# A change to a kernel

A Trainium2 kernel in Tile. Each change is traced through the code before it is run; then its result is given, and at the end why.

## The inputs

From the reference program:

~~~python
kernel_name = 'mk_flamingo_gated_d1_seqx_r4_439fe1'
~~~

The reference program's inputs, by name, type and shape:

~~~text
x: float32 [8, 256, 512]
ctx_2048: float32 [8, 256, 512]
g_xattn: float32 [1]
g_ffn: float32 [1]
L0_xattn_Wq: float32 [1024, 512]
L0_xattn_Wk: float32 [512, 128]
L0_xattn_Wv: float32 [512, 128]
L0_xattn_Wsk: float32 [512, 128]
L0_xattn_Wsv: float32 [512, 128]
L0_xattn_Wo: float32 [512, 512]
L0_ffn_w_router: float32 [512, 128]
L0_ffn_w_gate: float32 [512, 2048]
L0_ffn_w_up: float32 [512, 2048]
L0_ffn_w_down: float32 [256, 512]
L0_ffn_amplitudes: float32 [128, 8, 2]
L0_ffn_expert_scale: float32 [128]
L0_ffn_shared_w_gate: float32 [512, 512]
L0_ffn_shared_w_up: float32 [512, 512]
L0_ffn_shared_w_down: float32 [512, 512]
~~~

## The kernel

This version passes the check below.

~~~python
from contextlib import ExitStack
from math import prod
import concourse.bass as bass
import concourse.tile as tile
from concourse import mybir
from concourse._compat import with_exitstack
from concourse.masks import make_identity
F32 = mybir.dt.float32
I32 = mybir.dt.int32
AF = mybir.ActivationFunctionType
ALU = mybir.AluOpType
AX = mybir.AxisListType
P = 128
B, T, HID = 8, 256, 512
NT = T // P
NC = HID // P
H, HK, D = 32, 8, 16
G = H // HK
NPAIR = HK // 2
Q = 32
NB = T // Q
NW = 3
WIN = 64
COLS = 2 * NW * Q
NK, I = 8, 256
E, TOPK = 128, 4
SI = 512
NSI = SI // P
LN_EPS, EPS = 1e-5, 1e-8
MASKED = 1e32
@with_exitstack
def gated_block(
    ctx: ExitStack,
    tc: tile.TileContext,
    x: bass.AP,
    context_t: bass.AP,
    g_xattn: bass.AP,
    g_ffn: bass.AP,
    wq: bass.AP,
    wk: bass.AP,
    wv: bass.AP,
    wsk: bass.AP,
    wsv: bass.AP,
    wo: bass.AP,
    w_router: bass.AP,
    w_gate: bass.AP,
    w_up: bass.AP,
    w_down: bass.AP,
    amplitudes: bass.AP,
    expert_scale: bass.AP,
    sw_gate: bass.AP,
    sw_up: bass.AP,
    sw_down: bass.AP,
    out: bass.AP,
):
    nc = tc.nc
    const = ctx.enter_context(tc.tile_pool(name="const", bufs=1))
    one = ctx.enter_context(tc.tile_pool(name="one", bufs=1))
    two = ctx.enter_context(tc.tile_pool(name="two", bufs=2))
    three = ctx.enter_context(tc.tile_pool(name="three", bufs=3))
    four = ctx.enter_context(tc.tile_pool(name="four", bufs=4))
    small = ctx.enter_context(tc.tile_pool(name="small", bufs=4))
    PS = bass.MemoryType.PSUM
    ps_sc = ctx.enter_context(tc.tile_pool(name="ps_sc", bufs=4, space=PS))
    ps_one = ctx.enter_context(tc.tile_pool(name="ps_one", bufs=1, space=PS))
    ps_gu = ctx.enter_context(tc.tile_pool(name="ps_gu", bufs=1, space=PS))
    sums = ctx.enter_context(
        tc.tile_pool(name="sums", bufs=1, space=bass.MemoryType.DRAM)
    )
    turns = [0]
    def next_bank(name):
        turns[0] += 1
        return ps_gu.tile([P, 2, T], F32, tag=f"gu{turns[0] % 3}", name=name)
    queue = []
    given = [-1.0]
    now = [0.0]
    GAP = 0.007
    def hold():
        me = object()
        queue.append(me)
        while queue[0] is not me or now[0] < given[0] + GAP:
            yield 0.4
    def give():
        queue.pop(0)
        given[0] = now[0]
    loaded = {}
    def load(b):
        xt = three.tile([P, NT, HID], F32, tag="x", name=f"x_{b}")
        nc.sync.dma_start(xt, x[b].rearrange("(t p) d -> p t d", p=P))
        return xt
    def load_context(b):
        ctT = one.tile([P, NC, T], F32, tag="sT" if b == 1 else "ctT", name=f"ctT_{b}")
        nc.sync.dma_start(ctT, context_t[b].rearrange("(c p) t -> p c t", p=P))
        return ctT
    def weight(src, rows, cols, name, eng):
        t = const.tile([P, rows // P, cols], F32, tag=name, name=name)
        eng.dma_start(t, src.rearrange("(c p) n -> p c n", p=P))
        return t
    x_0 = three.tile([P, NT, HID], F32, tag="x", name="x_0")
    ctT_0 = load_context(0)
    wsk_sb = weight(wsk, HID, HK * D, "wsk", nc.scalar)
    for t in range(NT):
        nc.sync.dma_start(x_0[:, t, :], x[0, t * P : (t + 1) * P, :])
    loaded[0] = x_0, ctT_0
    wq_sb = const.tile([P, 2 * NC, HID], F32, tag="wq", name="wq")
    for half, eng in enumerate((nc.scalar, nc.sync)):
        if half:
            wk_sb = weight(wk, HID, HK * D, "wk", nc.scalar)
        eng.dma_start(
            wq_sb[:, half * NC : (half + 1) * NC, :],
            wq[half * HID : (half + 1) * HID].rearrange("(c p) n -> p c n", p=P),
        )
    wsv_sb = weight(wsv, HID, HK * D, "wsv", nc.scalar)
    wv_sb = weight(wv, HID, HK * D, "wv", nc.sync)
    loaded[1] = load(1), load_context(1)
    ident = const.tile([P, P], F32, tag="ident", name="ident")
    make_identity(nc, ident)
    neghalf = const.tile([P, NT], F32, tag="neghalf", name="neghalf")
    nc.gpsimd.memset(neghalf, -0.5)
    def norm(xt, tiles, name):
        n = len(tiles)
        stats = small.tile([P, NT, 6], F32, tag="stats", name=f"st_{name}")
        mv = small.tile([P, NT, 2], F32, tag="mv", name=f"mv_{name}")
        for j, t in enumerate(tiles):
            nc.vector.bn_stats(stats[:, j, :], xt[:, t, :])
            nc.vector.bn_aggr(mv[:, j, :], stats[:, j, :])
        veps = small.tile([P, NT], F32, tag="veps", name=f"ve_{name}")
        nc.vector.tensor_scalar(veps[:, :n], mv[:, :n, 1], LN_EPS, None, op0=ALU.add)
        rstd = small.tile([P, NT], F32, tag="rstd", name=f"rs_{name}")
        nc.gpsimd.tensor_tensor(rstd[:, :n], veps[:, :n], neghalf[:, :n], ALU.pow)
        def normed():
            xns = []
            for j, t in enumerate(tiles):
                xn = two.tile([P, HID], F32, tag="xn", name=f"xn_{name}_{t}")
                nc.vector.tensor_scalar(
                    xn, xt[:, t, :], mv[:, j, 0:1], rstd[:, j : j + 1],
                    op0=ALU.subtract, op1=ALU.mult,
                )
                xns.append(xn)
            return xns
        return normed
    def transposed(dst, src, t, name, bank):
        pt = bank([P, NC, P], f"tr_{name}_{t}")
        for c in range(NC):
            nc.tensor.transpose(pt[:, c, :], src[:, c * P : (c + 1) * P], ident)
        return lambda: nc.scalar.copy(dst[:, :, t * P : (t + 1) * P], pt)
    first_normed = [norm(loaded[0][0], [t], f"a0_{t}")()[0] for t in range(NT)]
    rows_i = const.tile([P, 1], I32, tag="rows_i", name="rows_i")
    nc.gpsimd.iota(rows_i, pattern=[[0, 1]], base=0, channel_multiplier=1)
    odd_i = const.tile([P, 1], I32, tag="odd_i", name="odd_i")
    nc.vector.tensor_scalar(
        odd_i, rows_i, D, D.bit_length() - 1, op0=ALU.bitwise_and, op1=ALU.logical_shift_right
    )
    kmask = const.tile([P, 2], F32, tag="kmask", name="kmask")
    nc.vector.tensor_copy(kmask[:, 1:2], odd_i)
    nc.vector.tensor_scalar(
        kmask[:, 0:1], kmask[:, 1:2], -1.0, 1.0, op0=ALU.mult, op1=ALU.add
    )
    dist = three.tile([P, NPAIR, COLS], F32, tag="pr", name="dist")[:, 0, : NW * Q]
    slope = const.tile([P, 1], F32, tag="slope", name="slope")
    for g in range(G):
        d = dist[g * Q : (g + 1) * Q, :]
        nc.gpsimd.iota(
            d, pattern=[[-1, NW * Q]], base=WIN, channel_multiplier=1,
            allow_small_or_imprecise_dtypes=True,
        )
        nc.gpsimd.affine_select(
            out=d, in_=d, compare_op=ALU.is_ge, fill=MASKED, base=WIN,
            pattern=[[-1, NW * Q]], channel_multiplier=1,
        )
        nc.gpsimd.affine_select(
            out=d, in_=d, compare_op=ALU.is_ge, fill=MASKED, base=-1,
            pattern=[[1, NW * Q]], channel_multiplier=-1,
        )
        nc.gpsimd.memset(slope[g * Q : (g + 1) * Q, :], 2.0 ** (-8.0 * g / H))
    nbias = const.tile([P, HK, NW * Q], F32, tag="nbias", name="nbias")
    for kv in range(HK):
        nc.gpsimd.tensor_scalar(
            nbias[:, kv], dist, slope, 2.0 ** (-8.0 * G * kv / H), op0=ALU.mult, op1=ALU.mult
        )
    vpad = const.tile([P, NT * 2, (2 * HK + 1) * D], F32, tag="vpad", name="vpad")
    nc.gpsimd.memset(vpad.rearrange("p a n -> p (a n)"), 0.0)
    vbd = const.tile([P, P // Q, NT * 2, HK, 2 * D], F32, tag="vbd", name="vbd")
    gates = const.tile([P, 2], F32, tag="gates", name="gates")
    tg = const.tile([P, 2], F32, tag="tg", name="tg")
    wo_sb = const.tile([P, 2, 2, HID], F32, tag="wo", name="wo")
    mix = const.tile([E, NK], F32, tag="mix", name="mix")
    later = {}
    def other_weights():
        nc.sync.dma_start(gates[:, 0:1], g_xattn.partition_broadcast(P))
        nc.sync.dma_start(gates[:, 1:2], g_ffn.partition_broadcast(P))
        wo_v = wo.rearrange("(c kg r) n -> c r kg n", c=4, kg=4)
        for c in range(4):
            nc.sync.dma_start(
                wo_sb[c * 32 : (c + 1) * 32].rearrange("r kh gp n -> r (kh gp) n"), wo_v[c]
            )
        amp = const.tile([E, NK, 2], F32, tag="amp", name="amp")
        nc.sync.dma_start(amp, amplitudes)
        escale = const.tile([E, 1], F32, tag="escale", name="escale")
        nc.sync.dma_start(escale, expert_scale.rearrange("(e o) -> e o", o=1))
        later["wr"] = weight(w_router, HID, E, "wr", nc.sync)
        return amp, escale
    def feed_forward_weights():
        for i in range(2):
            for g in range(1, 5):
                load_gu(i, g)
        later["wd"] = weight(w_down, I, HID, "wd", nc.sync)
        later["sd"] = weight(sw_down[SI // 2 :], SI // 2, HID, "sd", nc.sync)
    def coefficients(amp, escale):
        nc.scalar.activation(tg, gates, AF.Tanh)
        psq = const.tile([E, NK, 2], F32, tag="psq", name="psq")
        nc.gpsimd.tensor_tensor(psq, amp, amp, ALU.mult)
        nc.gpsimd.tensor_tensor(mix, psq[:, :, 0], psq[:, :, 1], ALU.add)
        msum = const.tile([E, 1], F32, tag="msum", name="msum")
        nc.vector.tensor_reduce(msum, mix, AX.X, ALU.add)
        nc.vector.tensor_scalar(msum, msum, EPS, None, op0=ALU.add)
        mrec = const.tile([E, 1], F32, tag="mrec", name="mrec")
        nc.vector.reciprocal(mrec, msum)
        nc.vector.tensor_scalar(mix, mix, mrec, escale, op0=ALU.mult, op1=ALU.mult)
        nc.vector.tensor_scalar(mix, mix, 0.5, None, op0=ALU.mult)
    wgu = {}
    PIECES = NK + 2
    HALF = HID // 2
    scratch = {
        (k, g): sums.tile([P, 2, I], F32, tag=f"s{k}_{g}", name=f"s{k}_{g}")
        for k in range(NK)
        for g in range(1, 5)
    }
    def load_gu(i, g):
        b, k = divmod(i, PIECES)
        if b >= B or (k >= NK and g > 2):
            return
        wgu[i, g] = ts = [
            two.tile([P, 2, I], F32, tag=f"w{g}{j}", name=f"w{g}{j}_{i}")
            for j in range(1 if g == 3 else 2)
        ]
        if k >= NK:
            for half in range(2):
                nc.sync.dma_start(ts[half], (sw_gate if g == 1 else sw_up)[k - NK, half])
            return
        if g != 3 or b == 0:
            nc.sync.dma_start(ts[0], (w_gate, w_gate, w_up, w_up)[g - 1][k, int(g in (2, 4))])
        if b > 0:
            nc.sync.dma_start(ts[-1], scratch[k, g])
    def load_down(b, ic):
        wgu[b, "sd", ic] = t = two.tile([P, 2, I], F32, tag="w30", name=f"sd_{b}_{ic}")
        nc.sync.dma_start(t.rearrange("p c n -> p (c n)"), sw_down[ic * P : (ic + 1) * P, :])
    def after(i, g):
        b, k = divmod(i, PIECES)
        if g < 3:
            load_gu(i + 2, g)
        elif k < NK - 2:
            load_gu(i + 2, g)
        elif g == 3:
            load_down(b, k - (NK - 2))
        else:
            load_gu((b + 1) * PIECES + k - NK + 2, g)
    AFTER, BEFORE = 1.8, 0.8
    projected = {}
    ready = set()
    def project_first():
        xt, ctT = loaded[0]
        xnT = two.tile([P, NC, T], F32, tag="xo", name="xnT_0")
        kT = two.tile([P, 2, 2, T], F32, tag="kT", name="kT_0")
        qT = two.tile([P, NB, G, Q], F32, tag="qT", name="qT_0")
        tiles = [slice(t * P, (t + 1) * P) for t in range(NT)]
        def early(name, parts):
            bank = ps_sc.tile([P, 512], F32, tag="sc", name=name)
            return bank.rearrange("p (a n) -> p a n", a=parts)
        def keys(pk, s, cols):
            w_sb, src = ((wsk_sb, ctT), (wk_sb, xnT))[s]
            for c in range(NC):
                nc.tensor.matmul(
                    pk[:, s, cols], lhsT=w_sb[:, c, :], rhs=src[:, c, cols],
                    start=(c == 0), stop=(c == NC - 1),
                )
        def put_keys(pk, s, cols):
            for par in range(2):
                nc.scalar.activation(
                    kT[:, par, s, cols], pk[:, s, cols], AF.Copy, scale=kmask[:, par : par + 1]
                )
        def queries(pq, g, cols, cs):
            for c in cs:
                nc.tensor.matmul(
                    pq, lhsT=wq_sb[:, c, g * P : (g + 1) * P],
                    rhs=(ctT if c < NC else xnT)[:, c % NC, cols],
                    start=(c == 0), stop=(c == 2 * NC - 1),
                )
        def put_queries(pq, g, t):
            blocks = slice(t * NB // NT, (t + 1) * NB // NT)
            nc.scalar.activation(
                qT[:, blocks, g, :], pq.rearrange("p (b q) -> p b q", q=Q), AF.Copy, scale=-0.25
            )
        pk = early("pk_0", 2)
        keys(pk, 0, slice(0, T))
        pqs = [next_bank(f"pq_0_{g}")[:, 0, :P] for g in range(G - 1)]
        pqs.append(ps_one.tile([P, P], F32, tag="one", name="pq_0_3"))
        for g in range(G):
            queries(pqs[g], g, tiles[0], range(NC))
        put_keys(pk, 0, slice(0, T))
        transposed(xnT, first_normed[0], 0, "x0", lambda shape, name: early(name, NC))()
        keys(pk, 1, tiles[0])
        for g in range(G):
            queries(pqs[g], g, tiles[0], range(NC, 2 * NC))
        put_keys(pk, 1, tiles[0])
        for g in range(G):
            put_queries(pqs[g], g, 0)
        projected[0] = kT, qT
        yield 0.0
        evict = transposed(
            xnT, first_normed[1], 1, "x0",
            lambda shape, name: next_bank(name).rearrange("p t (a n) -> p (t a) n", n=P),
        )
        yield 0.5
        evict()
        pk = next_bank("pk_0_1")
        keys(pk, 1, tiles[1])
        yield 0.6
        put_keys(pk, 1, tiles[1])
        pv = next_bank("pv_0").rearrange("p t (s n) -> p t s n", s=2)
        for t in range(NT):
            for s, (w_sb, src) in enumerate(((wsv_sb, ctT), (wv_sb, xnT))):
                for c in range(NC):
                    nc.tensor.matmul(
                        pv[:, t, s, :], lhsT=src[:, c, tiles[t]], rhs=w_sb[:, c, :],
                        start=(c == 0), stop=(c == NC - 1),
                    )
            yield 1.0
        put_values(pv)
        ready.add("values")
        for g in range(G):
            pq = next_bank(f"pq_0_{g}_1")[:, 0, :P]
            queries(pq, g, tiles[1], range(2 * NC))
            yield 1.0
            put_queries(pq, g, 1)
    def put_values(pv):
        nc.scalar.copy(
            vpad[:, :, D:].rearrange("p a (k r) -> p a k r", r=2 * D)[:, :, :, :D],
            pv.rearrange("p t s (k d) -> p (t s) k d", d=D),
        )
    def project(b):
        def own():
            yield from hold()
        def bank(shape, name):
            return ps_one.tile(shape, F32, tag="one", name=name)
        free = give
        if b > 1:
            while b > 2 and b - 3 not in stored:
                yield 0.5
            loaded[b] = load(b), load_context(b)
            yield 16.0
        xt, ctT = loaded[b]
        normed = norm(xt, range(NT), f"a{b}")
        yield 3.0
        xns = normed()
        yield 3.0
        xnT = two.tile([P, NC, T], F32, tag="xo", name=f"xnT_{b}")
        for t in range(NT):
            yield from own()
            evict = transposed(xnT, xns[t], t, f"x{b}", bank)
            yield AFTER
            evict()
            free()
            yield BEFORE
        kT = two.tile([P, 2, 2, T], F32, tag="kT", name=f"kT_{b}")
        yield from own()
        pk = bank([P, 2, T], f"pk_{b}")
        for s, (w_sb, src) in enumerate(((wsk_sb, ctT), (wk_sb, xnT))):
            for c in range(NC):
                nc.tensor.matmul(
                    pk[:, s, :], lhsT=w_sb[:, c, :], rhs=src[:, c, :],
                    start=(c == 0), stop=(c == NC - 1),
                )
            yield AFTER
        for par in range(2):
            for s in range(2):
                nc.scalar.activation(
                    kT[:, par, s, :], pk[:, s, :], AF.Copy, scale=kmask[:, par : par + 1],
                )
        free()
        yield BEFORE
        qT = two.tile([P, NB, G, Q], F32, tag="qT", name=f"qT_{b}")
        for g in range(G):
            yield from own()
            pq = bank([P, T], f"pq_{b}_{g}")
            for c in range(2 * NC):
                nc.tensor.matmul(
                    pq, lhsT=wq_sb[:, c, g * P : (g + 1) * P],
                    rhs=(ctT if c < NC else xnT)[:, c % NC, :],
                    start=(c == 0), stop=(c == 2 * NC - 1),
                )
                if c % NC == NC - 1:
                    yield AFTER
            nc.scalar.activation(
                qT[:, :, g, :], pq.rearrange("p (b q) -> p b q", q=Q), AF.Copy, scale=-0.25
            )
            free()
            yield BEFORE
        projected[b] = kT, qT
        yield from own()
        pv = bank([P, NT, 2, HK * D], f"pv_{b}")
        for t in range(NT):
            for s, (w_sb, src) in enumerate(((wsv_sb, ctT), (wv_sb, xnT))):
                for c in range(NC):
                    nc.tensor.matmul(
                        pv[:, t, s, :], lhsT=src[:, c, t * P : (t + 1) * P], rhs=w_sb[:, c, :],
                        start=(c == 0), stop=(c == NC - 1),
                    )
            yield AFTER
        put_values(pv)
        free()
        yield BEFORE
    def attention(b):
        while b not in projected:
            yield 0.2
        kT, qT = projected.pop(b)
        oT = two.tile([P, 2, 2, T], F32, tag="xo", name=f"oT_{b}")
        groups = [
            (par, qb)
            for t in range(NT)
            for par in range(2)
            for qb in range(t * NB // NT, (t + 1) * NB // NT, 2)
        ]
        def seen(row, qb):
            return row.rearrange("p (s k) -> p s k", s=2)[:, :, max(0, NW - 1 - qb) * Q :]
        def score(i):
            par, qb0 = groups[i]
            scs = [
                ps_sc.tile([P, 2 * COLS + P], F32, tag="sc", name=f"sc_{b}_{i}_{p}")
                for p in range(NPAIR)
            ]
            for j in range(2):
                qb = qb0 + j
                first = max(0, qb - NW + 1)
                for p in range(NPAIR):
                    rows = slice(32 * p, 32 * (p + 1))
                    nc.tensor.matmul(
                        seen(scs[p][:, j * COLS : (j + 1) * COLS], qb),
                        lhsT=qT[rows, qb].rearrange("p g q -> p (g q)"),
                        rhs=kT[rows, par, :, first * Q : (qb + 1) * Q],
                        start=True, stop=True,
                    )
            return scs
        def soften(i, j, p, scs, pr, nmax, den):
            par, qb0 = groups[i]
            part = seen(pr[:, p, :], qb0 + j)
            n = part.shape[2]
            bias = nbias[:, 2 * p + par, NW * Q - n :]
            nc.vector.tensor_tensor_reduce(
                out=part, in0=seen(scs[p][:, j * COLS : (j + 1) * COLS], qb0 + j),
                in1=bass.AP(
                    tensor=bias.tensor, offset=bias.offset,
                    ap=[list(bias.ap[0]), [0, 2], [1, n]],
                ),
                scale=1.0, scalar=3.0e38, op0=ALU.add, op1=ALU.min,
                accum_out=nmax[:, p : p + 1],
            )
            exps.append((part, nmax[:, p : p + 1], den[:, p : p + 1]))
        def exponentials():
            for part, nmax, den in exps:
                nc.scalar.activation(
                    part, part, AF.Exp, bias=nmax, scale=-1.0, accum_out=den
                )
            exps.clear()
        exps = []
        def divide(i, j, pr, den):
            rden = small.tile([P, NPAIR], F32, tag="rden", name=f"rd_{b}_{i}_{j}")
            nc.vector.reciprocal(rden, den)
            for p in range(NPAIR):
                part = seen(pr[:, p, :], groups[i][1] + j)
                nc.gpsimd.tensor_scalar(
                    part, part, rden[:, p : p + 1], 1.0, op0=ALU.mult, op1=ALU.mult
                )
        def turn(u, pr, pt):
            qb = groups[u // 2][1] + u % 2
            lo = max(0, NW - 1 - qb) * Q
            nc.vector.transpose(
                pt[:, u % 4].rearrange("p c (s k) -> p (c s) k", s=2)[:, :, lo:],
                pr.rearrange("p c (s k) -> p (c s) k", s=2)[:, :, lo:],
            )
        def values(m, s, pt, scs):
            par, qb0 = groups[2 * m]
            kbs = range(max(0, qb0 - NW + 1), qb0 + P // Q)
            for kb in kbs:
                lo, hi = max(kb, qb0) - qb0, min(kb + NW - qb0, P // Q)
                for c in range(NPAIR):
                    for gp in range(2):
                        rows = slice(64 * gp, 64 * (gp + 1))
                        col = (s * NW + NW - 1 - qb0 - lo + kb) * Q
                        at = pt[rows, lo, c, col : col + Q]
                        moving = bass.AP(
                            tensor=at.tensor, offset=at.offset,
                            ap=[list(at.ap[0]), [NPAIR * COLS - Q, hi - lo], [1, Q]],
                        )
                        nc.tensor.matmul(
                            scs[gp][
                                32 * c : 32 * (c + 1), 2 * COLS + lo * Q : 2 * COLS + hi * Q
                            ],
                            lhsT=vbd[
                                rows, kb % (P // Q), kb // (P // Q) * 2 + s, 2 * c + par, :
                            ],
                            rhs=moving,
                            start=(kb == kbs[0] and s == 0),
                            stop=(kb == kbs[-1] and s == 1),
                            skip_group_check=True,
                        )
        def take(m, scs):
            par, qb0 = groups[2 * m]
            for gp in range(2):
                nc.scalar.copy(
                    oT[:, gp, par, qb0 * Q : qb0 * Q + P], scs[gp][:, 2 * COLS :]
                )
        n = len(groups)
        prs, dens, pts = {}, {}, {}
        for u in range(2 * n + 4):
            i, j = divmod(u, 2)
            if u == (1 if b > 0 else 3):
                while "values" not in ready:
                    yield 0.2
                for qd in range(P // Q):
                    for g in range(G):
                        at = D * (1 - g % 2)
                        nc.sync.dma_start(
                            vbd[g * Q : (g + 1) * Q, qd].rearrange("p a k r -> p a (k r)"),
                            vpad[qd * Q : (qd + 1) * Q, :, at : at + 2 * HK * D],
                        )
            m = i // 2 - 1 if i >= 3 and i % 2 else None
            if j == 0:
                if i < n:
                    scs = score(i)
                elif m is not None:
                    scs = [
                        ps_sc.tile([P, 2 * COLS + P], F32, tag="sc", name=f"sc_{b}_{i}_{p}")
                        for p in range(2)
                    ]
            if m is not None:
                values(m, j, pts[m], scs)
            exponentials()
            if i < n:
                prs[u] = three.tile([P, NPAIR, COLS], F32, tag="pr", name=f"pr_{b}_{u}")
                nmax = small.tile([P, NPAIR], F32, tag="nmax", name=f"nm_{b}_{u}")
                dens[u] = small.tile([P, NPAIR], F32, tag="den", name=f"dn_{b}_{u}")
            yield 1.0
            for step, ps in enumerate(((0,), (1,), (2, 3))):
                exponentials()
                for p in ps:
                    if i < n:
                        soften(i, j, p, scs, prs[u], nmax, dens[u])
                if step == (0 if b > 0 else 1) and 0 <= u - 1 < 2 * n:
                    divide((u - 1) // 2, (u - 1) % 2, prs[u - 1], dens.pop(u - 1))
                if step == (1 if b > 0 else 2) and 0 <= u - 2 < 2 * n:
                    k = (u - 2) // 4
                    if (u - 2) % 4 == 0:
                        pts[k] = two.tile(
                            [P, P // Q, NPAIR, COLS], F32, tag="pt", name=f"pt_{b}_{k}"
                        )
                    turn(u - 2, prs.pop(u - 2), pts[k])
                if step == 1 and j == 1 and m is not None:
                    take(m, scs)
                    if m == n // 4 - 1:
                        start(tail(b, 0, oT), 0.30 if b > 0 else 0.22, total=37.0)
                if u < 2 * n + 2:
                    yield 1.0 if i < n else 0.8
        start(tail(b, 1, oT), 0.31 if b > 0 else 0.16, total=37.0)
        yield 0.1
    hTs, coef, turned = {}, {}, set()
    sides = {}
    def token_sums(b, hT):
        sT = one.tile([P, NC, T], F32, tag="sT", name=f"sT_{b}").rearrange(
            "p s (c n) -> p s c n", n=P
        )
        a11, a12 = hT[:, : NC // 2, :P], hT[:, NC // 2 :, :P]
        a21, a22 = hT[:, : NC // 2, P:], hT[:, NC // 2 :, P:]
        nc.vector.tensor_add(sT[:, 0], a21, a22)
        nc.vector.tensor_sub(sT[:, 1], sT[:, 0], a11)
        nc.vector.tensor_sub(sT[:, 2], a11, a21)
        nc.vector.tensor_sub(sT[:, 3], a12, sT[:, 1])
        return sT
    def tail(b, t, oT):
        mine = []
        def take_bank():
            mine.append("fed" in ready)
            if mine[-1]:
                yield from hold()
        def give_bank():
            if mine[-1]:
                give()
        def bank(shape, name):
            if mine[-1]:
                return ps_one.tile(shape, F32, tag="one", name=name)
            flat = next_bank(name).rearrange("p a n -> p (a n)")[:, : prod(shape[1:])]
            return flat.rearrange("p (a n) -> p a n", a=shape[1]) if len(shape) == 3 else flat
        n = f"{b}_{t}"
        xt, _ = loaded[b]
        yield 2.0
        while t > 0 and (b, t - 1) not in turned:
            yield 0.4
        yield from take_bank()
        po = bank([P, HID], f"po_{n}")
        for ch in range(4):
            nc.tensor.matmul(
                po, lhsT=oT[:, ch // 2, ch % 2, t * P : (t + 1) * P],
                rhs=wo_sb[:, ch % 2, ch // 2, :], start=(ch == 0), stop=(ch == 3),
            )
        yield 4.5
        nc.vector.scalar_tensor_tensor(
            out=xt[:, t, :], in0=po, scalar=tg[:, 0:1], in1=xt[:, t, :],
            op0=ALU.mult, op1=ALU.add,
        )
        give_bank()
        normed = norm(xt, [t], f"f{b}")
        yield 2.5
        (xn,) = normed()
        yield 3.0
        if t == 0:
            hTs[b] = two.tile([P, NC, T], F32, tag="hT", name=f"hT_{b}")
        hT = hTs[b]
        yield from take_bank()
        evict = transposed(hT, xn, t, f"f{b}", bank)
        yield 2.5
        evict()
        give_bank()
        yield 2.5
        turned.add((b, t))
        if t == NT - 1:
            sides[b] = token_sums(b, hT)
        yield from take_bank()
        pl = bank([P, E], f"pl_{n}")
        for c in range(NC):
            nc.tensor.matmul(
                pl, lhsT=hT[:, c, t * P : (t + 1) * P], rhs=later["wr"][:, c, :],
                start=(c == 0), stop=(c == NC - 1),
            )
        yield 3.5
        nmax = small.tile([P, 1], F32, tag="rnm", name=f"rnm_{n}")
        nc.vector.tensor_reduce(nmax, pl, AX.X, ALU.max, negate=True)
        prob = one.tile([P, E + 4], F32, tag="prob", name=f"prob_{n}")
        nc.gpsimd.memset(prob[:, E:], -1.0)
        den = small.tile([P, 1], F32, tag="rdn", name=f"rdn_{n}")
        nc.scalar.activation(prob[:, :E], pl, AF.Exp, bias=nmax, scale=1.0, accum_out=den)
        give_bank()
        yield 2.5
        rden = small.tile([P, 1], F32, tag="rrd", name=f"rrd_{n}")
        nc.vector.reciprocal(rden, den)
        nc.vector.tensor_scalar(prob[:, :E], prob[:, :E], rden, None, op0=ALU.mult)
        top = small.tile([P, 8], F32, tag="top", name=f"top_{n}")
        nc.vector.max(out=top, in_=prob[:, :E])
        tsum = small.tile([P, 1], F32, tag="tsum", name=f"tsum_{n}")
        nc.vector.tensor_reduce(tsum, top[:, :TOPK], AX.X, ALU.add)
        nc.vector.memset(top[:, TOPK:], -1.0)
        rest = one.tile([P, E + 4], F32, tag="rest", name=f"rest_{n}")
        nc.vector.match_replace(out=rest, in_to_replace=top, in_values=prob, imm_value=0.0)
        sel = rest[:, :E]
        nc.vector.tensor_sub(sel, prob[:, :E], sel)
        nc.vector.tensor_scalar(tsum, tsum, EPS, None, op0=ALU.add)
        rts = small.tile([P, 1], F32, tag="rts", name=f"rts_{n}")
        nc.vector.reciprocal(rts, tsum)
        yield 4.0
        yield from take_bank()
        pst = bank([P, P], f"pst_{n}")
        nc.tensor.transpose(pst, sel, ident)
        yield 2.5
        selT = one.tile([P, P], F32, tag="selT", name=f"selT_{n}")
        nc.scalar.copy(selT, pst)
        give_bank()
        yield 1.5
        yield from take_bank()
        pc = bank([P, NK], f"pc_{n}")
        nc.tensor.matmul(pc, lhsT=selT, rhs=mix, start=True, stop=True)
        yield 2.5
        cf = small.tile([P, NK], F32, tag="cf", name=f"cf_{n}")
        nc.vector.tensor_scalar(cf, pc, rts, None, op0=ALU.mult)
        give_bank()
        coef[b, t] = cf
        yield 0.0
    def sub(k, which):
        (b11, t1), (b21, t2), (b12,), (b22, t4) = (wgu[k, g] for g in range(1, 5))
        if which == 1:
            nc.vector.tensor_sub(t1, b12, b11)
        elif which == 3:
            nc.vector.tensor_sub(b12, b22, b12)
        else:
            nc.gpsimd.tensor_sub(t2, b22, t1)
            nc.gpsimd.tensor_sub(t4, b21, t2)
    def keep(k, *groups):
        for g in groups:
            nc.sync.dma_start(scratch[k, g], wgu[k, g][-1])
    stored = set()
    def tanh(gate, name):
        th = four.tile([P, I], F32, tag="th", name=name)
        nc.scalar.activation(th, gate, AF.Tanh, scale=0.5)
        return th
    def silu2(th, gate):
        nc.vector.scalar_tensor_tensor(
            out=th, in0=th, scalar=1.0, in1=gate, op0=ALU.add, op1=ALU.mult
        )
    def feed_forward(b):
        while b > 0 and b - 1 not in stored:
            yield 0.2
        while b not in sides:
            yield 0.2
        ready.add("fed")
        hT = hTs[b]
        xt, _ = loaded[b]
        mixed = [one.tile([P, I], F32, tag=f"mixed{t}", name=f"mixed_{b}_{t}") for t in range(NT)]
        ths = {}
        sT = sides.pop(b)
        lower, upper = range(NC // 2), range(NC // 2, NC)
        sides_of = {
            1: [hT[:, c, :P] for c in lower],
            2: [hT[:, c, :P] for c in upper],
            3: [sT[:, 3, c, :] for c in lower],
            4: [hT[:, c, P:] for c in upper],
            5: [sT[:, 0, c, :] for c in lower],
            6: [sT[:, 1, c, :] for c in lower],
            7: [sT[:, 2, c, :] for c in lower],
        }
        weights_of = {1: (1, 0), 5: (1, 1), 2: (2, 0), 6: (2, 1), 7: (3, 0), 3: (4, 0), 4: (4, 1)}
        def block(k, m, dst, first=False):
            g, j = weights_of[m]
            w = wgu[b * PIECES + k, g][j]
            for c in range(NC // 2):
                nc.tensor.matmul(
                    dst, lhsT=sides_of[m][c], rhs=w[:, c, :],
                    start=(first and c == 0), stop=(c == NC // 2 - 1), skip_group_check=True,
                )
        odd, even, tiles = {}, {}, {}
        def tmp(pool, tag, k):
            t = tiles[tag, k] = pool.tile([P, I], F32, tag=tag, name=f"{tag}_{b}_{k}")
            return t
        def one_and_five(k):
            odd[k] = next_bank(f"m15_{b}_{k}")
            block(k, 1, odd[k][:, 0, :], first=True)
            block(k, 5, odd[k][:, 1, :])
            after(b * PIECES + k, 1)
        def keep_one_and_five(k):
            nc.scalar.copy(tmp(two, "u", k), odd[k][:, 0, :])
            nc.scalar.copy(tmp(two, "m5", k), odd[k][:, 1, :])
        def seven_and_six(k):
            even[k] = next_bank(f"m76_{b}_{k}")
            block(k, 7, even[k][:, 0, :], first=True)
            block(k, 6, even[k][:, 1, :])
            after(b * PIECES + k, 3)
        def keep_seven(k):
            u, m7 = tiles["u", k], tmp(two, "m7", k)
            nc.scalar.copy(m7, even[k][:, 0, :])
            yield 0.6
            nc.vector.tensor_add(u, u, even[k][:, 1, :])
            nc.gpsimd.tensor_add(m7, m7, u)
            nc.gpsimd.tensor_add(m7, m7, tiles.pop(("m5", k)))
        def two_and_three(k):
            block(k, 2, odd[k][:, 0, :])
            block(k, 3, odd[k][:, 1, :])
            after(b * PIECES + k, 2)
        def first_tile(k):
            bank = odd.pop(k)
            nc.vector.tensor_add(tmp(one, "up0", k), tiles["u", k], bank[:, 1, :])
            th = tanh(bank[:, 0, :], f"th_{b}_0_{k}")
            yield 0.6
            silu2(th, bank[:, 0, :])
            ths[k, 0] = th
        def four(k):
            block(k, 4, even[k][:, 0, :])
            after(b * PIECES + k, 4)
        def second_gate(k):
            gate = tmp(one, "gate1", k)
            nc.vector.tensor_add(gate, tiles.pop(("u", k)), even.pop(k)[:, 0, :])
            yield 0.5
            th = tanh(gate, f"th_{b}_1_{k}")
            yield 0.6
            silu2(th, gate)
            ths[k, 1] = th
        def mix_product(k, t):
            th, up = ths.pop((k, t)), tiles.pop(("m7" if t else "up0", k))
            nc.vector.scalar_tensor_tensor(
                out=th if k else mixed[t], in0=th, scalar=coef[b, t][:, k : k + 1], in1=up,
                op0=ALU.mult, op1=ALU.mult,
            )
            if k:
                nc.gpsimd.tensor_add(mixed[t], mixed[t], th)
        first = b == 0
        if first:
            keep(0, 1)
        for k in range(NK):
            more = first and k + 1 < NK
            one_and_five(k)
            if first:
                keep(k, 3)
            if k:
                yield from first_tile(k - 1)
            yield 1.13 if k else 1.73
            if k:
                four(k - 1)
            keep_one_and_five(k)
            if k:
                mix_product(k - 1, 0)
                yield 0.86
            if first:
                keep(k, 2)
            seven_and_six(k)
            if k:
                yield from second_gate(k - 1)
            if more:
                sub(k + 1, 1)
            yield 0.63 if k else 1.73
            if first:
                keep(k, 4)
            two_and_three(k)
            if k:
                mix_product(k - 1, 1)
            yield from keep_seven(k)
            if more:
                sub(k + 1, 3)
                sub(k + 1, 2)
            yield 1.13
            if more:
                keep(k + 1, 1)
        i = b * PIECES + NK
        shT = one.tile([P, NSI, T], F32, tag="shT", name=f"shT_{b}")
        def act(ic, pg):
            th = tanh(pg[:, 0, :], f"sth_{b}_{ic}")
            yield 0.7
            silu2(th, pg[:, 0, :])
            nc.vector.scalar_tensor_tensor(
                out=shT[:, ic, :], in0=th, scalar=0.5, in1=pg[:, 1, :],
                op0=ALU.mult, op1=ALU.mult,
            )
        last = None
        for ic in range(NSI):
            pg = next_bank(f"ps_{b}_{ic}")
            for j in range(2):
                w = wgu[i + ic // 2, j + 1]
                for c in range(NC):
                    nc.tensor.matmul(
                        pg[:, j, :], lhsT=w[c // 2][:, c % 2, ic % 2 * P : (ic % 2 + 1) * P],
                        rhs=hT[:, c, :], start=(c == 0), stop=(c == NC - 1),
                    )
                if ic == 0:
                    if j == 0:
                        yield from first_tile(NK - 1)
                        yield 1.13
                        four(NK - 1)
                        mix_product(NK - 1, 0)
                        yield 0.86
                    else:
                        yield from second_gate(NK - 1)
                        yield 0.63
            if ic % 2:
                for g in range(1, 3):
                    after(i + ic // 2, g)
            cost = 3.46 if ic > 0 else 0.0
            if last is not None:
                yield from act(*last)
                cost -= 0.7
            last = ic, pg
            if ic == 1:
                mix_product(NK - 1, 1)
            yield cost
            if ic == 2:
                pm = next_bank(f"pm_{b}").rearrange("p t (j n) -> p t j n", j=2)
                for t in range(NT):
                    for j in range(2):
                        nc.tensor.transpose(
                            pm[:, t, j, :], mixed[t][:, j * P : (j + 1) * P], ident
                        )
        mT = one.tile([P, NT, 2, P], F32, tag="mT", name=f"mT_{b}")
        nc.scalar.copy(mT, pm)
        late = act(*last)
        down = [wgu[b, "sd", ic].rearrange("p c n -> p (c n)") for ic in range(NSI // 2)]
        down += [later["sd"][:, ic, :] for ic in range(NSI // 2)]
        pds = []
        for t in range(NT):
            po = next_bank(f"pd_{b}_{t}").rearrange("p a n -> p (a n)")
            pds.append(po)
            for ic in range(NSI // 2):
                nc.tensor.matmul(
                    po, lhsT=shT[:, ic, t * P : (t + 1) * P], rhs=down[ic],
                    start=(ic == 0), stop=False,
                )
        for k in range(2):
            load_gu((b + 1) * PIECES + k, 3)
        cost = 3.46
        for step in late:
            yield step
            cost -= step
        yield cost
        for t, po in enumerate(pds):
            inner = [(mT[:, t, j, :], later["wd"][:, j, :]) for j in range(2)]
            inner += [
                (shT[:, ic, t * P : (t + 1) * P], down[ic]) for ic in range(NSI // 2, NSI)
            ]
            for j, (lhsT, rhs) in enumerate(inner):
                nc.tensor.matmul(po, lhsT=lhsT, rhs=rhs, start=False, stop=(j == len(inner) - 1))
            yield 3.46
            nc.vector.scalar_tensor_tensor(
                out=xt[:, t, :], in0=po, scalar=tg[:, 1:2], in1=xt[:, t, :],
                op0=ALU.mult, op1=ALU.add,
            )
            nc.sync.dma_start(out[b, t * P : (t + 1) * P, :], xt[:, t, :])
        stored.add(b)
    EARLY, FIRST = -0.2, -0.04
    active = []
    def start(gen, length, at=None, total=8.0):
        active.append([now[0] if at is None else at, gen, length / total])
    def once(what, *args):
        what(*args)
        yield 0.0
    def run(until):
        while active:
            item = min(active, key=lambda a: a[0])
            if item[0] >= until:
                return
            now[0] = item[0]
            cost = next(item[1], None)
            if cost is None:
                active.remove(item)
            else:
                item[0] += cost * item[2]
    with tc.manual_schedule():
        first = project_first()
        next(first)
        coef_in = other_weights()
        start(attention(0), 0.42, at=-0.62, total=74.1)
        start(first, 0.12, at=-0.615, total=7.1)
        start(project(1), 0.48, at=-0.54, total=44.0)
        start(once(feed_forward_weights), 1.0, at=-0.52)
        start(once(coefficients, *coef_in), 1.0, at=-0.46)
        for k, which in enumerate((1, 3, 2)):
            start(once(sub, 0, which), 1.0, at=-0.32 + 0.03 * k)
        at = -0.2
        while 0 not in sides:
            at += 0.005
            run(at)
        for b in range(B):
            if b > 0:
                run(b + EARLY)
                if b + 1 < B:
                    start(attention(b + 1), 0.86, at=b + EARLY, total=74.1)
                run(float(b))
                at = float(b)
            else:
                start(attention(1), 0.74, at=max(at, FIRST), total=74.1)
            start(feed_forward(b), b + 1.0 - at, at=at, total=73.2)
            if b + 2 < B:
                start(project(b + 2), 0.62, at=b + 0.01, total=60.0)
        run(float(B + 1))
_INS = [
    "x", "ctx_2048", "g_xattn", "g_ffn",
    "L0_xattn_Wq", "L0_xattn_Wk", "L0_xattn_Wv", "L0_xattn_Wsk", "L0_xattn_Wsv", "L0_xattn_Wo",
    "L0_ffn_w_router", "L0_ffn_w_gate", "L0_ffn_w_up", "L0_ffn_w_down",
    "L0_ffn_amplitudes", "L0_ffn_expert_scale",
    "L0_ffn_shared_w_gate", "L0_ffn_shared_w_up", "L0_ffn_shared_w_down",
]
def kernel(**inputs):
    import numpy as np
    import concourse.bacc as bacc
    from concourse.bass_utils import run_bass_kernel_spmd
    nc = bacc.Bacc("TRN2", target_bir_lowering=False, num_devices=1)
    arrays, args = {}, []
    for name in _INS:
        a = np.asarray(inputs[name])
        if name == "L0_xattn_Wq":
            a = a.reshape(-1, HK, G, D).transpose(0, 2, 1, 3).reshape(a.shape)
        if name == "ctx_2048":
            a = a.transpose(0, 2, 1)
        if name.endswith(("w_gate", "w_up")):
            a = a.reshape(2, 2, P, -1, I).transpose(3, 0, 2, 1, 4)
        a = np.ascontiguousarray(a)
        arrays[f"in_{name}"] = a
        args.append(
            nc.dram_tensor(f"in_{name}", a.shape, mybir.dt.from_np(a.dtype), kind="ExternalInput").ap()
        )
    args.append(nc.dram_tensor("out_0", (B, T, HID), F32, kind="ExternalOutput").ap())
    with tile.TileContext(nc) as tc:
        gated_block(tc, *args)
    r = run_bass_kernel_spmd(nc, [arrays], core_ids=[0])
    return r.results[0]["out_0"]
~~~

## The check

Each version is built for the chip and then run in the instruction-level simulator with its race detector on. The run must end, and the outputs must be finite and agree with the reference within bounds. A version can fail by a data race, a semaphore race, a deadlock, NaN or inf, wrong values, a read of memory that it has not written, or a refusal by the build. The simulator fills memory that was never written with NaN and refuses most reads of bytes that still belong to an earlier tile. Tile gives a tile its slot at its first write; tiles of one tag take their slots in the order in which the code first writes them, while other ready work may be reordered; a deadlock over slots is found when the kernel is built. The race detector takes semaphore waits and drains, with what follows from them, as order. Queue order serves between TensorE's matmuls and transposes, except in the row-tile case below; on another engine it does not order a compute instruction's write after an earlier compute instruction's read, whatever the distance. It also counts as data races, when nothing orders them, two engines on one PSUM bank and 32-partition quadrant, reads included; two matmuls from different row tiles of one tiling mode into one bank and quadrant; and two Pool instructions in which different Q7 cores both read or both write the same 16 partitions, the cores being counted from each operand's start partition. A wait on an engine's compute instruction covers its earlier compute instructions. Most reads of SBUF or PSUM bytes last written under another tensor's name are refused, padding included.

## Change 1, to the kernel above

~~~diff
--- before.py
+++ after.py
@@ -922,7 +922,7 @@
         coef_in = other_weights()
         start(attention(0), 0.42, at=-0.62, total=74.1)
         start(first, 0.12, at=-0.615, total=7.1)
-        start(project(1), 0.48, at=-0.54, total=44.0)
+        start(project(1), 0.54, at=-0.54, total=44.0)
         start(once(feed_forward_weights), 1.0, at=-0.52)
         start(once(coefficients, *coef_in), 1.0, at=-0.46)
         for k, which in enumerate((1, 3, 2)):
~~~

### Trace

1. One hunk: `start(project(1), 0.48, at=-0.54, total=44.0)` becomes 0.54. Shapes, tags and indices stay. The step per unit grows from 0.48/44 = 0.010909 to 0.54/44 = 0.012273. What moves is the point in the code order at which project(1) emits its work: tags `xn`, `xo`, `kT`, `qT`, PSUM tag `one`, `vpad`, and the reads of `ctT_1`.

2. Project(1) by units. `yield 3.0` twice gives 6.0. Two transposes at 1.8 + 0.8 reach 11.2, keys 15.6, four query groups of 4.4 reach 33.2. There `projected[b] = kT, qT` is set and pv t=0 is emitted. pv t=1 follows at 35.0, `put_values` at 36.8. The pause `BEFORE` is 0.8 × 0.012273 = 0.0098, above `GAP` 0.007, so `hold` passes at once while nobody else queues.
   Times before: pv t=0 -0.1778, t=1 -0.1582, values -0.1385. After: -0.1325, -0.1105, -0.0884.

3. Could attention(1) copy the previous batch's `vpad`? It waits only on `projected`, since "values" is already in `ready`. It starts at `max(at, FIRST)` = -0.04, after -0.0884. Attention(0) copied `vpad` near -0.552. The V values are in order.

4. Does the `xo` order matter? `oT_0` is first written in `take` at u=7, 30 units: -0.62 + 30 × 0.005668 = -0.450. `xnT_1` was first written at 7.8 units, -0.4549, and now at -0.4443, so the two swap. Both need at most `xnT_0`'s slot, whose last readers end with project_first near -0.495. The swap is harmless.

5. `xn`: a1 is written at -0.503 and its last transposes are emitted at 8.6 units, -0.434. tail(0, 0) starts at 46 units of attention(0), -0.359, so those slots are free. `kT_1` and `qT_1` are each second in a two-slot tag.

6. PSUM tag `one`: tail(0, 1) asks for `pst` at about -0.0906, while project(1) holds until -0.0884. It waits in `queue` and gets its turn after the gap. `coef[0, 1]` then lands near -0.05, before `mix_product(0, 1)` at about +0.017. No key is missing.

7. `ctT_1`: `tag="sT" if b == 1 else "ctT"` in pool `one`, one slot. The next tile of that tag is `sT_0` in `token_sums`. Is every reader of `ctT_1` emitted before `sT_0` is written?
   Attention(0) has 16 × 4 + 2 × 3.4 + 2 = 72.8 units, so tail(0, 1) starts at -0.62 + 0.41263 = -0.20737. `(0, 0)` entered `turned` near -0.258, so there is no wait. Up to `sides[b] = token_sums(b, hT)` it takes 2 + 4.5 + 2.5 + 3 + 2.5 + 2.5 = 17 units of 0.16/37, 0.07351, giving -0.13386.
   Before the change, both pv parts (-0.1778, -0.1582) came earlier. After it, pv t=0 at -0.1325 and t=1 at -0.1105 come later, and both read `src[:, c, ...]` of `ctT_1` through `wsv_sb`.

8. Is that only a stall or a cycle? The first `nc.vector.tensor_add(sT[:, 0], a21, a22)` must wait for the release of `ctT_1`, which needs pv t=1. The loop `while 0 not in sides` steps `at` by 0.005, so it leaves at about -0.13, and feed_forward(0) starts there. Its first action is `one_and_five(0)`, whose `block(k, 5, ...)` reads `sT[:, 0, c, :]` on TensorE. That is emitted at -0.13, ahead of pv t=1 at -0.1105 on the same engine.
   TensorE matmuls start and complete in program order, as the Trainium skill states for that queue. So block 5 waits for VectorE's `sT_0`, `sT_0` waits for the slot, and the slot waits for pv t=1 behind block 5. This closes a cycle.

9. Could reordering dissolve it? The code runs under `tc.manual_schedule()`, whose name says the written order is kept. Its implementation is not printed. The timing margin is wide: 0.0195 between block 5 and pv t=1, with no hold wait to shift project(1).

10. Ranking: steps 3 to 6 close. The slot cycle over `sT` is fixed by the emission order, so it would be met on every schedule and at the build. A stale read of `ctT_1` is less likely, since the new tile's slot waits for all accessors of the old one. The forecast is a deadlock.

Verdict before the run: it deadlocks (chance of passing: 5 in 100).

### Result

The version deadlocked.

~~~text
DeadlockException: Deadlock detected!
Tile sT_0_1303 (needed by I-1304, InstTensorTensor from kernel.py::574) is waiting for a slot of tag 'sT' of pool 'one' (bufs=1); all of that tag's slots are held by ctT_1_102.
Tile w30_2_1372 (needed by I-1373, InstDMACopy from kernel.py::242) is waiting for a slot of tag 'w30' of pool 'two' (bufs=2); all of that tag's slots are held by w30_0_494, w30_1_505.
If the tiles on a line above must be live at the same time, raise bufs= for their tag or give some of them another tag.
  line 974, in kernel: with tile.TileContext(nc) as tc:
~~~

## Trying a fix

Steps 7 and 8 found this fault. The first line of the message is theirs: `sT_0` waits for the one slot of tag 'sT', held by `ctT_1`. The second line, `w30_2` behind `w30_0` and `w30_1`, follows from feed_forward(0) being stuck. Waiting in `tail` keeps 0.54.

~~~diff
--- before.py
+++ after.py
@@ -407,4 +407,6 @@
                         start=(c == 0), stop=(c == NC - 1),
                     )
+            if t == NT - 1:
+                ready.add(("context read", b))
             yield AFTER
         put_values(pv)
@@ -624,4 +626,6 @@
         turned.add((b, t))
         if t == NT - 1:
+            while b == 0 and ("context read", 1) not in ready:
+                yield 0.4
             sides[b] = token_sums(b, hT)
         yield from take_bank()
~~~

The last matmuls on `ctT_1` are now emitted before `sT_0` is written and before block 5 enters the TensorE queue, so the cycle is gone. Feed_forward(0) starts near -0.11 instead of -0.13. The tail's `pst` then follows project(1)'s last `one` bank, and `coef[0, 1]` lands near -0.03, before its use near +0.03. Attention(1) still starts at -0.04. The remaining risk is a slot order disturbed by the small shift, which seems low. Chance of passing: 91 in 100.

The patched version passed the check.

Three times given before the run are slightly off: `feed_forward(0)` starts at about -0.105, `coef[0, 1]` lands near -0.037 and is used near +0.039; their order is as stated. The run confirms that the written order no longer closes the cycle; the patched version was not run on a chip. The patch cures the fault: `tail` writes `sT_0` only after the last matmul that reads `ctT_1` is emitted. It gives up the earlier emission of `token_sums` and of the start of `feed_forward(0)`. Starting `project(1)` before about -0.563 would be another place to mend, untested.

## Why change 1 failed

The deciding rule is that `pool` `one` gives each tag one slot, and the next tile of tag `sT` waits until the readers of the present one end. It comes from `bufs=1` in the code and from the message. The wait becomes a cycle only because block 5 stands ahead of pv t=1 in TensorE's program order. With 0.48 the two V parts of `project(1)` fell at -0.1778 and -0.1582, ahead of `token_sums`; that timing was the only protection.

On a chip. The build stops while the instructions are being ordered, so no program exists and nothing reaches a chip.

The trace in hindsight. The forecast of a deadlock was right. Steps 7 and 8 decided it; their times recount the same, and the patched version, which puts pv t=1 back ahead of `sT_0` and block 5, passed.

Step 8 has one false phrase, "Its first action is `one_and_five(0)`": `keep(0, 1)` is emitted before it, and block 1 before block 5, none of which frees `ctT_1`.

Step 9 rested on the name `tc.manual_schedule()`, whose body is not printed; the message settles that nothing freed the slot. The trace did not foresee the `w30` line.

To carry over. When a pacing constant of a hand-ordered schedule changes, list the tiles that share a one-slot tag and recompute whether each reader of the old tile is still emitted, on its own in-order engine, ahead of every instruction that waits, directly or through other engines, for the new tile.
